# Deeper and re-split final summation (five load buffers, sums on Pool), with earlier expert-weight splitting and some shared-FFN residual work moved from Pool to DVE

A Trainium2 kernel in raw Bass, reviewed for correctness before it was run.

## The reference

~~~python
import numpy as np
import jax
import jax.numpy as jnp
def _softmax(x, axis=-1):
    return jax.nn.softmax(x, axis=axis)
def _gelu(x):
    return jax.nn.gelu(x, approximate=True)
def _silu(x):
    return jax.nn.silu(x)
def _sigmoid(x):
    return jax.nn.sigmoid(x)
def _layernorm(x, axis=-1, eps=1e-05):
    m = jnp.mean(x, axis=axis, keepdims=True)
    v = jnp.var(x, axis=axis, keepdims=True)
    return (x - m) / jnp.sqrt(v + eps)
def _scatter_add(tgt, idx, src, axis=0):
    return tgt.at[idx].add(src)
def _segment_sum(src, seg, n):
    return jax.ops.segment_sum(src, seg, n)
kernel_name = 'mk_adaln_ffn_d1_seqx_r8_a362b8'
def setup_inputs(seed: int=0):
    np.random.seed(seed)
    _w = jnp.asarray
    def _rec_inputs():
        import jax
        import jax.numpy as jnp
        _rk = jax.random.key(seed)
        x = -0.000125 + 0.9999 * jax.random.normal(jax.random.fold_in(_rk, 1), (128, 32, 256), jnp.float32)
        _lenS = 32 - jax.random.randint(jax.random.fold_in(_rk, 7), (128,), 0, max(1, 32 // 4) + 1, jnp.int32)
        _lenS2 = 32 - jax.random.randint(jax.random.fold_in(_rk, 8), (128,), 0, max(1, 32 // 4) + 1, jnp.int32)
        itok_B_0_7 = jax.random.randint(jax.random.fold_in(_rk, 11), (128,), 0, 8, jnp.int32)
        fside_8xS_0 = -0.00162727 + 0.0609077 * jax.random.normal(jax.random.fold_in(_rk, 12), (8, 32), jnp.float32)
        return (x, itok_B_0_7, fside_8xS_0)
    x, itok_B_0_7, fside_8xS_0 = _rec_inputs()
    def _L0_cond_setup():
        import jax, jax.numpy as jnp
        import numpy as np
        B, C, T = (64, 32, 256)
        D, N = (32, 8)
        key = jax.random.key(seed)
        k_x, k_s, k_w, k_b = jax.random.split(key, 4)
        scale = 1.0 / np.sqrt(C)
        x = jax.random.normal(k_x, (B, C, T), dtype=jnp.float32)
        subjects = jax.random.randint(k_s, (B,), 0, N, dtype=jnp.int64)
        weights = jax.random.normal(k_w, (N, C, D), dtype=jnp.float32) * scale
        bias = jax.random.normal(k_b, (N, D), dtype=jnp.float32) * scale
        return {'x': x, 'subjects': subjects, 'weights': weights, 'bias': bias}
    _L0_cond_all = _L0_cond_setup()
    _L0_cond_in = {k: v for k, v in _L0_cond_all.items() if k in ('weights',)}
    del _L0_cond_all
    def _L0_ffn_setup():
        import jax, jax.numpy as jnp
        import numpy as np
        B, T = (1, 64)
        DIM = 256
        MOE_INTER = 176
        N_EXPERTS = 64
        TOPK = 6
        N_SHARED = 2
        SHARED_INTER = N_SHARED * MOE_INTER
        CAPACITY = 128
        ROUTE_SCALE = 1.0
        key = jax.random.key(seed)
        ks = jax.random.split(key, 8)
        def w(k, shape, fan_in):
            return jax.random.normal(k, shape, jnp.float32) * fan_in ** (-0.5)
        return {'x': jax.random.normal(ks[0], (B, T, DIM), jnp.float32), 'gate_w': w(ks[1], (N_EXPERTS, DIM), DIM), 'w1': w(ks[2], (N_EXPERTS, MOE_INTER, DIM), DIM), 'w2': w(ks[3], (N_EXPERTS, DIM, MOE_INTER), MOE_INTER), 'w3': w(ks[4], (N_EXPERTS, MOE_INTER, DIM), DIM), 'sw1': w(ks[5], (SHARED_INTER, DIM), DIM), 'sw2': w(ks[6], (DIM, SHARED_INTER), SHARED_INTER), 'sw3': w(ks[7], (SHARED_INTER, DIM), DIM)}
    _L0_ffn_all = _L0_ffn_setup()
    _L0_ffn_in = {k: v for k, v in _L0_ffn_all.items() if k in ('gate_w', 'w1', 'w2', 'w3', 'sw1', 'sw2', 'sw3')}
    del _L0_ffn_all
    return {'x': x, 'itok_B_0_7': itok_B_0_7, 'fside_8xS_0': fside_8xS_0, 'L0_cond_weights': _L0_cond_in['weights'], 'L0_ffn_gate_w': _L0_ffn_in['gate_w'], 'L0_ffn_w1': _L0_ffn_in['w1'], 'L0_ffn_w2': _L0_ffn_in['w2'], 'L0_ffn_w3': _L0_ffn_in['w3'], 'L0_ffn_sw1': _L0_ffn_in['sw1'], 'L0_ffn_sw2': _L0_ffn_in['sw2'], 'L0_ffn_sw3': _L0_ffn_in['sw3']}
def reference(x, itok_B_0_7, fside_8xS_0, L0_cond_weights, L0_ffn_gate_w, L0_ffn_w1, L0_ffn_w2, L0_ffn_w3, L0_ffn_sw1, L0_ffn_sw2, L0_ffn_sw3):
    import jax
    import jax.numpy as jnp
    def _L0_cond_ref(x, subjects, weights, bias):
        import jax, jax.numpy as jnp
        import numpy as np
        B, C, T = (64, 32, 256)
        D, N = (32, 8)
        w = weights[subjects]
        b = bias[subjects]
        out = jnp.einsum('bct,bcd->bdt', x, w)
        out = out + b[:, :, None]
        return out
    def _L0_ffn_ref(x, gate_w, w1, w2, w3, sw1, sw2, sw3):
        import jax, jax.numpy as jnp
        import numpy as np
        B, T = (1, 64)
        DIM = 256
        MOE_INTER = 176
        N_EXPERTS = 64
        TOPK = 6
        N_SHARED = 2
        SHARED_INTER = N_SHARED * MOE_INTER
        CAPACITY = 128
        ROUTE_SCALE = 1.0
        Bb, Tt, D = x.shape
        xf = x.reshape(-1, D)
        N = xf.shape[0]
        logits = xf @ gate_w.T
        scores = jax.nn.softmax(logits, axis=-1)
        gate_vals, idx = jax.lax.top_k(scores, TOPK)
        gate_vals = gate_vals * ROUTE_SCALE
        E = gate_w.shape[0]
        fe = idx.reshape(-1)
        ft = jnp.repeat(jnp.arange(N), TOPK)
        onehot = (fe[:, None] == jnp.arange(E)[None, :]).astype(jnp.int32)
        pos = jnp.take_along_axis(jnp.cumsum(onehot, axis=0) - 1, fe[:, None], axis=1)[:, 0]
        keep = pos < CAPACITY
        buf = jnp.full((E, CAPACITY), N, dtype=jnp.int32)
        buf = buf.at[fe, pos].set(ft.astype(jnp.int32), mode='drop')
        xpad = jnp.concatenate([xf, jnp.zeros((1, D), xf.dtype)], axis=0)
        xe = xpad[buf]
        h = jax.nn.silu(jnp.einsum('ecd,eid->eci', xe, w1)) * jnp.einsum('ecd,eid->eci', xe, w3)
        ye = jnp.einsum('eci,edi->ecd', h, w2)
        pc = jnp.minimum(pos, CAPACITY - 1)
        op = ye[fe, pc] * keep[:, None].astype(ye.dtype)
        routed = (op * gate_vals.reshape(-1)[:, None]).reshape(N, TOPK, D).sum(axis=1)
        z = jax.nn.silu(xf @ sw1.T) * (xf @ sw3.T) @ sw2.T
        return (routed + z).reshape(Bb, Tt, D)
    x = x + _L0_ffn_ref(_L0_cond_ref(x, itok_B_0_7, L0_cond_weights, fside_8xS_0), L0_ffn_gate_w, L0_ffn_w1, L0_ffn_w2, L0_ffn_w3, L0_ffn_sw1, L0_ffn_sw2, L0_ffn_sw3)
    return x
_drawn_inputs = setup_inputs
def setup_inputs(seed=0):
    import zlib
    import numpy as np
    out = dict(_drawn_inputs(seed))
    spreads = {}
    factors = {}
    for name, (base, spread) in spreads.items():
        noise = np.random.default_rng([zlib.crc32(name.encode()), seed]).standard_normal(out[name].shape)
        drawn = base * np.exp(spread * noise) if base else spread * noise
        out[name] = jnp.asarray(drawn.astype(out[name].dtype))
    for name, factor in factors.items():
        out[name] = (out[name] * factor).astype(out[name].dtype)
    return out
~~~

## The kernel before

This version passed the check below.

Parts that the change does not touch are left out, as marked.

~~~python
import numpy as np
import concourse.bass as bass
from concourse import mybir
from contextlib import ExitStack
F32, I32, BF16, F16 = mybir.dt.float32, mybir.dt.int32, mybir.dt.bfloat16, mybir.dt.float16
F32R = mybir.dt.float32r
ACT, ALU, AX = mybir.ActivationFunctionType, mybir.AluOpType, mybir.AxisListType
B, C, T = 128, 32, 256
NSUB = 8
D = T
E, TOPK, INTER, CAP = 64, 6, 176, 128
SINTER = 2 * INTER
P = 128
N = B * C
NT = N // P
SPT = P // C
KD = D // P
GT = 4
NG = NT // GT
GTOK = GT * P
ROW = D + E
IH = INTER // 2
SCH = [(0, 128), (128, 128), (256, SINTER - 256)]
UNITS = 2 * len(SCH)
HTOK = GTOK // 2
EARLY = 5
NB = NG // 2
YSLOTS = 6
SPG = GTOK // C
SLOTS = 4
BUFS = 3
CW = C + 1
BIG = 3.0e38
GONE = -3.0e38
FLOOR = -87.3
UNCHOSEN = 64 * 128
HALF_N = N // 2
def wait(eng, sem, count):
    if not (isinstance(count, int) and count <= 0):
        eng.wait_ge(sem, count)
def wait_apart(eng, sem, count, passed):
    if not (isinstance(count, int) and count <= 0):
        eng.wait_ge(sem, count)
        eng.sem_inc(passed, 1)
def SLOT_OF(b, par):
    return (2 * b + par) % YSLOTS if isinstance(b, int) else b * -4 + (12 + par)
def build_adaln_moe(nc, x, subj, table, gate_t, w13_t, w2_t, sw13_t, sw2_t, out):
# ... lines 48 to 50 left out
    with ctx:
        def sb(name, shape, dt):
            return ctx.enter_context(nc.sbuf_tensor(name, shape, dt))
        def sem(name):
            return ctx.enter_context(nc.semaphore(name))
        rows_dram = nc.dram_tensor("rows_dram", (N, ROW), F32).ap()
        acc_dram = [nc.dram_tensor(f"acc{a}_dram", (N + CAP, D), F32).ap() for a in range(2)]
        rows_tiles = rows_dram.rearrange("(i p) n -> p i n", p=P)
        acc_tiles = [a[0:N, :].rearrange("(i p) n -> p i n", p=P) for a in acc_dram]
        x_all = sb("x_all", [P, NT, D], F32)
        yhi = sb("yhi", [P, KD, YSLOTS * GTOK], F32R)
        ylo = sb("ylo", [P, KD, YSLOTS * GTOK], F32R)
        sw13hi = sb("sw13hi", [P, KD, 2 * SINTER], F32R)
        sw13lo = sb("sw13lo", [P, KD, 2 * SINTER], F32R)
        sw2hi = sb("sw2hi", [P, len(SCH), D], F32R)
        sw2lo = sb("sw2lo", [P, len(SCH), D], F32R)
        gate_sb = sb("gate_sb", [P, KD, E], F32)
        subj_sb = sb("subj_sb", [P, B], I32)
        subj32 = sb("subj32", [P, B + 2 * SPG, 2], BF16)
        table_sb = sb("table_sb", [P, 2, CW], F32)
        tab3 = sb("tab3", [P, 2, 3, CW], BF16)
        tab_left = sb("tab_left", [P, 2, 2, CW], F32)
        rowdiff = sb("rowdiff", [P, 2, C], BF16)
        bias = sb("bias", [P, 2, GT], F32)
        wblk = sb("wblk", [P, 2, GT, P], F32)
        blocks = sb("blocks", [P, SPT, C], F32)
        ytr = sb("ytr", [P, GT, KD, P], F32)
        front = sb("front", [P, max(2 * GT * D + 2 * GTOK, SLOTS * (ROW + D) + 4 * P + 4 * INTER)], F32)
        yrow = front[:, 0:2 * GT * D].rearrange("p (a q n) -> p a q n", a=2, q=GT)
        sel = front[:, 2 * GT * D:2 * GT * D + 2 * GTOK].bitcast(BF16).rearrange("p (a h n) -> p a h n", a=2, h=2)
        def carve(start, *shape):
            size = int(np.prod(shape))
            names = "abc"[:len(shape)]
            v = front[:, start:start + size].rearrange(
                f"p ({' '.join(names)}) -> p {' '.join(names)}", **dict(zip(names, shape)))
            return v, start + size
        xe, at = carve(0, SLOTS, ROW)
        ey, at = carve(at, SLOTS, D)
        ehT, at = carve(at, 2, 2, P)
# ... lines 90 to 113 left out
        exp_h = sb("exp_h", [P, GT, 8], F16)
        back = sb("back", [P, 2 * GT * (P + 2 * E) * TOPK], F16)
        n_pos, n_exp = 2 * GT * P * TOPK, 2 * GT * E * TOPK
        onepos = back[:, 0:n_pos].rearrange("p (a q c k) -> p a q c k", a=2, q=GT, k=TOPK)
        oneexp = back[:, n_pos:n_pos + n_exp].rearrange("p (a q c k) -> p a q c k", a=2, q=GT, k=TOPK)
        payload = back[:, n_pos + n_exp:].rearrange("p (a q c k) -> p a q c k", a=2, q=GT, k=TOPK)
        n_sw13, n_sw2 = 2 * KD * 2 * SINTER, 2 * len(SCH) * D
        sw13 = back[:, 0:n_sw13].bitcast(F32).rearrange("p (k n) -> p k n", k=KD)
        sw2 = back[:, n_sw13:n_sw13 + n_sw2].bitcast(F32).rearrange("p (m n) -> p m n", m=len(SCH))
        acc_sb = [back[:, a * 2 * BUFS * GT * D:(a + 1) * 2 * BUFS * GT * D].bitcast(F32).rearrange("p (i q n) -> p i q n", i=BUFS, q=GT)
                  for a in range(2)]
        idxf = sb("idxf", [P, E], F32)
        empty = sb("empty", [P, E], F32)
        idx_read = sb("idx_read", [P, E], I32)
        idx_write = sb("idx_write", [P, E], I32)
        sg = sb("sg", [P, 2, HTOK], F32)
        hf = sb("hf", [P, 2, HTOK], F32)
        hThi = sb("hThi", [P, len(SCH), GTOK], F32R)
        hTlo = sb("hTlo", [P, len(SCH), GTOK], F32R)
        w13 = sb("w13", [P, SLOTS, KD, 2 * INTER], F32)
# ... lines 134 to 150 left out
        bank = [ctx.enter_context(nc.psum_tensor(f"bank{i}", [P, 512], F32)) for i in range(8)]
# ... lines 152 to 186 left out
        block = ctx.enter_context(nc.Block())
        def over_bodies(eng, body):
            body(0)
            body(1)
            with eng.Fori(2, NB) as b:
                body(b)
        def landed(e, slot):
            if isinstance(e, int):
                return ((e - SLOTS) // 2 + 1) * 16 if e >= SLOTS else 0
            return e * 8 - (SLOTS + slot % 2) * 8 + 16
        LATE = list(range(EARLY, NG))
        PAYS = {(NB - 1, 4): NG - 3, (NB, 0): NG - 2, (NB, 2): NG - 1}
        ORDER = [0, 1, 5, 2, 6, 7, 3, 4]
        AFTER = [(5, 5), (6, 1), (6, 3), (6, 5), (7, 1), (7, 4), (7, 5), None]
        @block.sync
        def _(sp):
            sp.dma_start(subj_sb[:, :], subj.to_broadcast([P, B])).then_inc(s["subj_in"], 16)
            sp.dma_start(table_sb[:, :, :], table.rearrange("(h p) w -> p h w", p=P)).then_inc(s["table_in"], 16)
            per = zeros.shape[1] // D
            acc_flat = [acc_dram[a][0:N, :].rearrange("(r p n) d -> r p (n d)", p=P, n=per) for a in range(2)]
            def load_group(g):
                sp.dma_start(x_all[:, g * GT:(g + 1) * GT, :], x_rows[:, g * GT:(g + 1) * GT, :]).then_inc(x_in[g % 2], 16)
            def store_scores(b):
                sp.wait_ge(s["score_done"], b + 1)
                sp.dma_start(rows_tiles[:, 2 * b * GT:2 * (b + 1) * GT, D:ROW],
                             scores.rearrange("p a q e -> p (a q) e")).then_inc(s["p_stored"], 16)
            def start_sum(g):
                sp.wait_ge(s["zadd_done"], g * 2 + 2)
                sp.dma_start(acc_tiles[0][:, g * GT:(g + 1) * GT, :], x_all[:, g * GT:(g + 1) * GT, :]).then_inc(s["acc_zero"], 16)
            load_group(0)
            load_group(1)
# ... lines 218 to 238 left out
            def load_w13(e, slot):
                wait(sp, s["wlo_done"], e - SLOTS + 1)
                sp.dma_start(w13[:, slot, :, :], w13_t[bass.ds(e, 1)].rearrange("a p k n -> p (a k) n")).then_inc(w13_in[slot], 16)
            def load_w2(e, slot):
                wait(sp, s["ey_done"], e - SLOTS + 1)
# ... lines 244 to 250 left out
                load_w13(SLOTS + slot, slot)
            with sp.Fori(1, E // SLOTS - 1) as it:
                for slot in range(SLOTS):
                    load_w2(it * SLOTS + slot, slot)
                    load_w13(it * SLOTS + (slot + 2), (slot + 2) % SLOTS)
            for e in range(E - SLOTS, E):
                load_w2(e, e % SLOTS)
                if e + 2 < E:
                    load_w13(e + 2, (e + 2) % SLOTS)
            for a in range(2):
                sp.wait_ge(acc_added[a], E // 2 * 16)
            def load_sums(n):
                g = ORDER[n]
                for a in range(2):
                    sp.dma_start(acc_sb[a][:, n % BUFS, :, :], acc_tiles[a][:, g * GT:(g + 1) * GT, :]).then_inc(acc_in[n % BUFS], 16)
            def store_result(g, tiles):
                i = g * GT + tiles[0]
                sp.dma_start(out_rows[:, i:i + len(tiles), :], x_all[:, i:i + len(tiles), :]).then_inc(s["out_stored"], 16)
            for n in range(BUFS):
                load_sums(n)
            for n in range(NG):
                sp.wait_ge(s["combined"], n + 1)
                if n + BUFS < NG:
                    load_sums(n + BUFS)
                if ORDER[n] < EARLY:
                    store_result(ORDER[n], range(GT))
                if n == NG - 4:
                    sp.wait_ge(s["zadd_done"], (LATE[0] + 1) * 2)
                    store_result(LATE[0], range(GT))
                if n == NG - 3:
                    sp.wait_ge(s["zadd_done"], (LATE[1] + 1) * 2)
                    store_result(LATE[1], range(GT))
            for h in range(2):
                sp.wait_ge(s["zadd_done"], (NG - 1) * 2 + h + 1)
                store_result(NG - 1, range(2 * h, 2 * h + 2))
            sp.wait_ge(s["out_stored"], (NG + 1) * 16)
        @block.gpsimd
        def _(pool):
            nc.gpsimd.memset(ident[:, :], 1.0)
            nc.gpsimd.memset(earlier[:, :], 1.0)
            nc.gpsimd.memset(mark[:, :], -float(UNCHOSEN))
            nc.gpsimd.memset(ones[:, :], 1.0)
            nc.gpsimd.memset(zeros_h[:, :], 0.0)
            nc.gpsimd.memset(zeros[:, :], 0.0)
            nc.gpsimd.iota(rowdiff[:, :, :], [[P, 2], [-1, C]], base=0, channel_multiplier=1, allow_small_or_imprecise_dtypes=True)
            nc.gpsimd.memset(carry[:, 0, :], 0.0)
            nc.gpsimd.memset(key[:, :, :, E:E + 2], BIG).then_inc(s["pool_const"], 1)
            pool.wait_ge(s["pool_const"], 1)
            nc.gpsimd.affine_select(out=ident[:, :], in_=ident[:, :], compare_op=ALU.is_equal, fill=0.0,
                                    base=0, pattern=[[-1, P]], channel_multiplier=1)
# ... lines 301 to 309 left out
            nc.gpsimd.iota(iota_c[:, :, :], [[1, P], [0, TOPK]], base=0, channel_multiplier=0,
                           allow_small_or_imprecise_dtypes=True).then_inc(s["consts"], 1)
            def left_of_h(g, u):
                m = SCH[u // 2][1]
                where = (slice(0, m), u // 2, slice((u % 2) * HTOK, (u % 2 + 1) * HTOK))
                pool.wait_ge(s["hThi_done"], g * UNITS + u + 1)
                nc.gpsimd.tensor_tensor(hTlo[where], hf[0:m, u % 2, :], hThi[where].bitcast(F32),
                                        ALU.subtract).then_inc(s["hTlo_done"], 1)
            def carry_of(g):
                pool.wait_ge(s["chosen_done"], g + 1)
                wait(pool, s["carry_done"], g)
                nc.gpsimd.tensor_tensor(pair[:, :, :], chosen[:, g * GT:g * GT + 2, :], chosen[:, g * GT + 2:g * GT + 4, :],
                                        ALU.add).then_inc(s["pair_done"], 1)
                pool.wait_ge(s["pair_done"], g + 1)
                nc.gpsimd.tensor_tensor(gsum[:, :], pair[:, 0, :], pair[:, 1, :], ALU.add).then_inc(s["gsum_done"], 1)
                pool.wait_ge(s["gsum_done"], g + 1)
                nc.gpsimd.tensor_tensor(carry[:, g + 1, :], carry[:, g, :],
                                        gsum[:, :], ALU.add).then_inc(s["carry_done"], 1)
            def scores_of(b):
                pool.wait_ge(s["recip_done"], b + 1)
                wait(pool, s["p_stored"], b * 16)
                nc.gpsimd.tensor_tensor(scores[:, :, :, :], exps[:, :, :, :],
                                        rsum[:, :, :].unsqueeze(3).to_broadcast([P, 2, GT, E]),
                                        ALU.mult).then_inc(s["score_done"], 1)
            def left_of_y(g, slot):
                pool.wait_ge(s["yhi_done"], g + 1)
                for k in range(KD):
                    where = (slice(None), k, slice(slot * GTOK, (slot + 1) * GTOK))
# ... lines 338 to 351 left out
                    left_of_y(b * 2, (b * 2) % YSLOTS)
                if shared:
                    left_of_h(b - 1, 3)
                    left_of_h(b - 1, 4)
                    left_of_h(b - 1, 5)
                if cond:
                    carry_of(b * 2)
                    left_of_y(b * 2 + 1, (b * 2 + 1) % YSLOTS)
            scores_of(NB - 1)
            for u in range(UNITS):
                left_of_h(NB, u)
            for par in range(2):
                pool.wait_ge(y_stored[par], NG // 2 * 16)
            pool.wait_ge(s["p_stored"], NB * 16)
            pool.wait_ge(s["idx_done"], 1)
            def gather(e, slot, rounds):
                if rounds is not None:
                    pool.wait_ge(s["xt_done"], e - SLOTS + 1)
                    pool.wait_ge(s["eh_done"], e - SLOTS + 1)
                wait_apart(pool, s["ri_done"], e + 1, s["pool_passed"])
                pool.indirect_dma_start(xe[:, slot, :], None, rows_dram, bass.IndirectOffsetOnAxis(ri[:, slot, 0:1], 0),
                                        bounds_check=N - 1, oob_is_err=False).then_inc(xe_in[slot], 16)
            def scatter(e, slot):
                a = slot % 2
                wait(pool, acc_added[a], (e - slot) // 2 * 16 + slot // 2 * 16 if isinstance(e, int) else e * 8 - a * 8)
                wait_apart(pool, s["wi_done"], e + 1, s["pool_passed"])
                wait_apart(pool, s["eyrow_done"], e + 1, s["pool_passed"])
                pool.indirect_dma_start(acc_dram[a], bass.IndirectOffsetOnAxis(wi[:, slot, 0:1], 0), ey[:, slot, :], None,
                                        bounds_check=N + CAP - 1, oob_is_err=True, compute_op=ALU.add).then_inc(acc_added[a], 16)
            for slot in range(SLOTS):
                gather(slot, slot, None)
            pool.wait_ge(s["acc_zero"], 2 * (NG + 1) * 16)
            for slot in range(SLOTS):
                gather(SLOTS + slot, slot, 1)
                scatter(slot, slot)
            with pool.Fori(1, E // SLOTS - 1) as it:
                for slot in range(SLOTS):
                    gather(it * SLOTS + (SLOTS + slot), slot, it + 1)
                    scatter(it * SLOTS + slot, slot)
            for slot in range(SLOTS):
                scatter(E - SLOTS + slot, slot)
            for n in range(NG):
                if ORDER[n] in LATE:
                    both = acc_sb[0][:, n % BUFS, :, :]
                    pool.wait_ge(acc_in[n % BUFS], (n // BUFS + 1) * 32)
                    nc.gpsimd.tensor_tensor(both, both, acc_sb[1][:, n % BUFS, :, :], ALU.add).then_inc(s["sum_done"], 1)
        @block.scalar
        def _(act):
            def load_table(function, before):
                wait(act, s["warm_done"], before)
                nc.scalar.activation(warm[:, :], zeros[:, 0:1], function).then_inc(s["warm_done"], 1)
            act.wait_ge(s["pool_const"], 1)
            load_table(ACT.Exp, 0)
            def round_shared_weights():
                act.wait_ge(s["sw_in"], 48)
                nc.scalar.copy(sw13hi[:, :, :], sw13[:, :, :])
                nc.scalar.copy(sw2hi[:, 0:2, :], sw2[:, 0:2, :])
                nc.scalar.copy(sw2hi[0:SCH[2][1], 2, :], sw2[0:SCH[2][1], 2, :]).then_inc(s["swhi_done"], 1)
            def take_rows(g, par, rounds):
                act.wait_ge(s["bias_done"], g + 1)
                wait(act, y_stored[par], rounds * 16)
                for q in range(GT):
                    act.wait_ge(s["y_done"], g * 2 + q // 2 + 1)
                    nc.scalar.activation(yrow[:, par, q, :], y_ps[q // 2][:, q % 2, :], ACT.Identity,
                                         bias=bias[:, par, q:q + 1]).then_inc(s["yrow_done"], 1)
            def take_yT(g):
                wait(act, s["lg_done"], g)
                wait(act, s["ylo_done"], g)
                for h in range(2):
                    act.wait_ge(s["yT_done"], g * 2 + h + 1)
                    nc.scalar.copy(ytr[:, 2 * h:2 * h + 2, :, :], yT_ps[h]).then_inc(s["ytr_done"], 1)
            def round_y(g, slot, b):
                act.wait_ge(s["ytr_done"], g * 2 + 2)
                wait(act, s["unit_done"], b * UNITS - UNITS)
                for k in range(KD):
                    last = nc.scalar.copy(yhi[:, k, bass.ds(slot * GTOK, GTOK)].rearrange("p (q c) -> p q c", q=GT), ytr[:, :, k, :])
# ... lines 428 to 434 left out
            def silu(g, u):
                m = SCH[u // 2][1]
                act.wait_ge(s["unit_done"], g * UNITS + u + 1)
                wait(act, s["hf_done"], g * UNITS + u - 1)
                nc.scalar.activation(sg[0:m, u % 2, :], unit_ps[u % 2][0:m, 0, :], ACT.Silu).then_inc(s["silu_done"], 1)
            def round_h(g, u):
                m = SCH[u // 2][1]
                act.wait_ge(s["hf_done"], g * UNITS + u + 1)
                wait(act, s["z_done"], g * 2)
                nc.scalar.copy(hThi[0:m, u // 2, (u % 2) * HTOK:(u % 2 + 1) * HTOK], hf[0:m, u % 2, :]).then_inc(s["hThi_done"], 1)
            def pay(r, par, tables=None):
                act.wait_ge(s["oneexp_done"], r + 1)
                wait(act, s["tab_done"], r - 1 if tables is None else tables)
                for q in range(GT):
                    last = nc.scalar.activation(payload[:, par, q, :, :], oneexp[:, par, q, :, :], ACT.Copy,
# ... lines 450 to 476 left out
                if shared:
                    round_h(b - 1, 4)
                    silu(b - 1, 5)
                round_y(b * 2 + 1, SLOT_OF(b, 1), b)
                if shared:
                    round_h(b - 1, 5)
                    pay(b * 2 - 2, 0)
                exp_of(b)
            over_bodies(act, body)
            for g in (NB - 1, NB):
                for u in range(UNITS):
                    silu(g, u)
                    if (g, u) in PAYS:
                        r = PAYS[g, u]
                        pay(r, r % 2)
                    round_h(g, u)
            def take_xT(e, slot):
                act.wait_ge(s["xt_done"], e + 1)
                wait(act, s["h_done"], e - 1)
                nc.scalar.copy(xeThi[slot % 2], xeT_ps[slot % 2]).then_inc(s["xhi_done"], 1)
            def round_w(e, slot, rounds):
                act.wait_ge(w13_in[slot], (rounds + 1) * 16)
                wait(act, s["h_done"], e - 1)
                nc.scalar.copy(w13hi[slot % 2], w13[:, slot, :, :]).then_inc(s["whi_done"], 1)
            def take_h(e, slot):
                act.wait_ge(s["h_done"], e + 1)
                wait(act, s["eh_done"], e - 1)
                nc.scalar.activation(eg[:, slot % 2, :], h_ps[slot % 2][:, 0:INTER], ACT.Silu).then_inc(s["eg_done"], 1)
            def take_y(e, slot):
                act.wait_ge(s["ey_done"], e + 1)
                wait(act, acc_added[slot % 2], landed(e, slot))
                nc.scalar.copy(ey[:, slot, :], ey_ps[slot % 2]).then_inc(s["eyrow_done"], 1)
            def steady(e, slot, rounds, more=True):
                take_xT(e + 1, slot + 1)
                take_h(e, slot)
                if more:
                    round_w(e + 2, (slot + 2) % SLOTS, rounds)
                take_y(e - 1, (slot - 1) % SLOTS)
            act.wait_ge(s["unit_done"], NB * UNITS)
            round_w(0, 0, 0)
            round_w(1, 1, 0)
            take_xT(0, 0)
            take_xT(1, 1)
            take_h(0, 0)
            round_w(2, 2, 0)
            for e in range(1, 1 + SLOTS):
                steady(e, e % SLOTS, (e + 2) // SLOTS)
            with act.Fori(1, (E - SLOTS) // SLOTS) as it:
                for j in range(SLOTS):
                    steady(it * SLOTS + (1 + j), (1 + j) % SLOTS, it + (3 + j) // SLOTS)
# ... lines 527 to 536 left out
        def _(dve):
# ... lines 538 to 543 left out
            nc.vector.memset(subj32[:, B:, :], 0.0)
            nc.vector.tensor_scalar(subj32[:, 0:B, :], subj_sb[:, :].unsqueeze(2).to_broadcast([P, B, 2]), float(C), None, ALU.mult).then_inc(s["subj32_done"], 1)
            dve.wait_ge(s["table_in"], 16)
            nc.vector.tensor_copy(tab3[:, :, 0, :], table_sb[:, :, :]).then_inc(s["tab3_done"], 1)
            dve.wait_ge(s["tab3_done"], 1)
            nc.vector.tensor_tensor(tab_left[:, 0, :, :], table_sb[:, :, :], tab3[:, :, 0, :], ALU.subtract).then_inc(s["tab_left_done"], 1)
            dve.wait_ge(s["tab_left_done"], 1)
            nc.vector.tensor_copy(tab3[:, :, 1, :], tab_left[:, 0, :, :]).then_inc(s["tab3_done"], 1)
            dve.wait_ge(s["tab3_done"], 2)
            nc.vector.tensor_tensor(tab_left[:, 1, :, :], tab_left[:, 0, :, :], tab3[:, :, 1, :], ALU.subtract).then_inc(s["tab_left_done"], 1)
            dve.wait_ge(s["tab_left_done"], 2)
            nc.vector.tensor_copy(tab3[:, :, 2, :], tab_left[:, 1, :, :]).then_inc(s["tab3_done"], 1)
# ... lines 556 to 637 left out
            def gated(g, u):
# ... lines 639 to 642 left out
                nc.vector.tensor_tensor(hf[0:m, u % 2, :], sg[0:m, u % 2, :], unit_ps[u % 2][0:m, 1, :],
                                        ALU.mult).then_inc(s["hf_done"], 1)
            def left_of_h(g, u):
                m = SCH[u // 2][1]
                where = (slice(0, m), u // 2, slice((u % 2) * HTOK, (u % 2 + 1) * HTOK))
                dve.wait_ge(s["hThi_done"], g * UNITS + u + 1)
                nc.vector.tensor_tensor(hTlo[where], hf[0:m, u % 2, :], hThi[where].bitcast(F32),
                                        ALU.subtract).then_inc(s["hTlo_done"], 1)
            def add_shared(g):
                for h in range(2):
                    dve.wait_ge(s["z_done"], g * 2 + h + 1)
                    xh = x_all[:, bass.ds(g * GT + 2 * h, 2), :]
                    nc.vector.tensor_tensor(xh, xh, z_ps[h], ALU.add).then_inc(s["zadd_done"], 1)
            dve.wait_ge(s["subj32_done"], 1)
            dve.wait_ge(s["pool_const"], 1)
            select(0)
            def split_shared_weights():
# ... lines 660 to 663 left out
                nc.vector.tensor_tensor(sw2lo[0:m2, 2, :], sw2[0:m2, 2, :], sw2hi[0:m2, 2, :].bitcast(F32),
                                        ALU.subtract).then_inc(s["swlo_done"], 1)
                dve.wait_ge(s["consts"], 1)
                nc.vector.tensor_copy(ids[:, :], ids_i[:, :]).then_inc(s["dve_const"], 1)
            def body(b):
# ... lines 669 to 682 left out
                    sums_of(b - 1)
                    gated(b - 1, 1)
                    slots_of(first - 2)
                    codes_of(first - 2)
                    gated(b - 1, 2)
                shifted_logits(first, 0, b)
                if shared:
                    one_hot_pos(first - 2, 0)
                    gated(b - 1, 3)
                    one_hot_exp(first - 2, 0)
                    slots_of(second - 2)
                    gated(b - 1, 4)
                    codes_of(second - 2)
                    gated(b - 1, 5)
                choose(first, 0)
                select(b + 1)
                shifted_logits(second, 1, b)
                if shared:
                    add_shared(b - 1)
            def read_index(e, slot, rounds):
                wait(dve, xe_in[slot], rounds * 16)
                nc.vector.tensor_copy(ri[:, slot, :], idx_read[:, bass.ds(e, 1)]).then_inc(s["ri_done"], 1)
            def write_index(e, slot):
                wait(dve, acc_added[slot % 2], landed(e, slot))
                nc.vector.tensor_copy(wi[:, slot, :], idx_write[:, bass.ds(e, 1)]).then_inc(s["wi_done"], 1)
            def indices():
                dve.wait_ge(s["tab_final"], 1)
                nc.vector.tensor_scalar(idxf[:, :], tab_ps, float(HALF_N), None, ALU.add).then_inc(s["idxf_done"], 1)
                nc.vector.tensor_scalar(empty[:, :], cnt_ps, iota_p[:, 0:1], dump_p[:, 0:1], ALU.is_le, ALU.mult).then_inc(s["empty_done"], 1)
                dve.wait_ge(s["idxf_done"], 1)
                nc.vector.tensor_copy(idx_read[:, :], idxf[:, :])
                dve.wait_ge(s["empty_done"], 1)
                nc.vector.tensor_tensor(idx_write[:, :], empty[:, :], idxf[:, :], ALU.add).then_inc(s["idx_done"], 1)
                dve.wait_ge(s["idx_done"], 1)
            over_bodies(dve, body)
# ... lines 718 to 738 left out
            one_hot_exp(NG - 1, 1)
            for u in range(1, 4):
                gated(g, u)
            indices()
            for e in range(SLOTS):
                read_index(e, e, 0)
            write_index(0, 0)
            for u in range(4, UNITS):
                gated(g, u)
            add_shared(g)
            def left_of_x(e, slot):
                dve.wait_ge(s["xhi_done"], e + 1)
                nc.vector.tensor_tensor(xeTlo[slot % 2], xeT_ps[slot % 2], xeThi[slot % 2].bitcast(F32),
                                        ALU.subtract).then_inc(s["xlo_done"], 1)
            def left_of_w(e, slot):
                dve.wait_ge(s["whi_done"], e + 1)
                nc.vector.tensor_tensor(w13lo[slot % 2], w13[:, slot, :, :], w13hi[slot % 2].bitcast(F32),
                                        ALU.subtract).then_inc(s["wlo_done"], 1)
            def score_h(e, slot):
                dve.wait_ge(s["eg_done"], e + 1)
                wait(dve, s["eht_done"], e - 1)
                nc.vector.scalar_tensor_tensor(eh[:, slot % 2, :], eg[:, slot % 2, :], xe[:, slot, bass.ds(e + D, 1)],
                                               h_ps[slot % 2][:, INTER:2 * INTER], ALU.mult, ALU.mult).then_inc(s["eh_done"], 1)
            def take_hT(e, slot):
                dve.wait_ge(s["eht_done"], e + 1)
                wait(dve, s["ey_done"], e - 1)
                nc.vector.tensor_copy(ehT[0:IH, slot % 2, :, :], ehT_ps[slot % 2]).then_inc(s["ehT_done"], 1)
            def steady(e, slot, rounds, more=True, next_x=True, next_w=True):
                take_hT(e - 1, (slot - 1) % SLOTS)
                if next_x:
                    left_of_x(e + 1, (slot + 1) % SLOTS)
                write_index(e, slot)
                score_h(e, slot)
                if next_w:
                    left_of_w(e + 2, (slot + 2) % SLOTS)
                if more:
                    read_index(e + SLOTS, slot, rounds + 1)
            left_of_w(0, 0)
            left_of_w(1, 1)
            left_of_x(0, 0)
            left_of_x(1, 1)
            score_h(0, 0)
            left_of_w(2, 2)
            read_index(SLOTS, 0, 1)
            for e in range(1, 1 + SLOTS):
                steady(e, e % SLOTS, e // SLOTS)
            with dve.Fori(1, (E - SLOTS) // SLOTS - 1) as it:
                for j in range(SLOTS):
                    e = 1 + j
                    steady(it * SLOTS + e, e % SLOTS, it + e // SLOTS)
            for e in range(E - 2 * SLOTS + 1, E):
                steady(e, e % SLOTS, e // SLOTS, e < E - SLOTS, e + 1 < E, e + 2 < E)
            take_hT(E - 1, (E - 1) % SLOTS)
            def combine(n):
                g = ORDER[n]
                mine = x_all[:, g * GT:(g + 1) * GT, :]
                first, second = acc_sb[0][:, n % BUFS, :, :], acc_sb[1][:, n % BUFS, :, :]
                if g < EARLY:
                    dve.wait_ge(acc_in[n % BUFS], (n // BUFS + 1) * 32)
                    nc.vector.tensor_tensor(mine, first, second, ALU.add).then_inc(s["combined"], 1)
                else:
                    dve.wait_ge(s["sum_done"], sum(i in LATE for i in ORDER[:n + 1]))
                    if AFTER[n][0] > g:
                        dve.wait_ge(s["zadd_done"], g * 2 + 2)
                    nc.vector.tensor_tensor(mine, mine, first, ALU.add).then_inc(s["combined"], 1)
            gated(EARLY, 0)
            left_of_h(EARLY, 0)
            for g in LATE:
                for u in range(1, UNITS):
                    gated(g, u)
                    left_of_h(g, u)
                    for n, after in enumerate(AFTER):
                        if after == (g, u):
                            combine(n)
                if g + 1 < NG:
                    gated(g + 1, 0)
                if AFTER[ORDER.index(g)][0] == g:
                    dve.wait_ge(s["combined"], ORDER.index(g) + 1)
                add_shared(g)
                if g + 1 < NG:
                    left_of_h(g + 1, 0)
            combine(NG - 1)
        @block.tensor
        def _(pe):
            mm = nc.tensor.matmul
            pe.wait_ge(s["pool_const"], 1)
            mm(tab_ps, zeros_h[:, :], zeros_h[:, 0:E], start=True, stop=False)
            def select_weights(g, par):
                pe.wait_ge(s["sel_done"], g + 1)
                wait(pe, s["ytr_done"], (g - par) * 2)
                for q in range(GT):
# ... lines 830 to 833 left out
                last.then_inc(s["selw_done"], 1)
            def rows(g, par, rounds):
                pe.wait_ge(s["wblk_done"], g + 1)
                pe.wait_ge(x_in[par], (rounds + 1) * 16)
                for h in range(2):
                    wait(pe, s["yrow_done"], g * GT + 2 * h - 2)
                    if par == 0:
                        wait(pe, s["zadd_done"], rounds * 2 + h - 3)
                    for q in range(2 * h, 2 * h + 2):
                        last = mm(y_ps[h][:, q % 2, :], wblk[:, par, q, :],
# ... lines 844 to 982 left out
            def up(e, slot):
                pe.wait_ge(s["xlo_done"], e + 1)
                pe.wait_ge(s["wlo_done"], e + 1)
                wait(pe, s["eh_done"], e - 1)
                n = 0
                i = slot % 2
                for k in range(KD):
                    for xt, wt in ((xeThi, w13hi), (xeThi, w13lo), (xeTlo, w13hi)):
                        last = mm(h_ps[i], xt[i][:, k, :], wt[i][:, k, :], start=(n == 0), stop=(n == 3 * KD - 1))
                        n += 1
                last.then_inc(s["h_done"], 1)
            def h_turn(e, slot):
                pe.wait_ge(s["eh_done"], e + 1)
# ... lines 996 to 998 left out
                last.then_inc(s["eht_done"], 1)
            def down_e(e, slot, rounds):
                pe.wait_ge(w2_in[slot], (rounds + 1) * 16)
                pe.wait_ge(s["ehT_done"], e + 1)
                wait(pe, s["eyrow_done"], e - 1)
                for k in range(2):
                    last = mm(ey_ps[slot % 2], ehT[0:IH, slot % 2, k, :], w2[:, slot, k, :], start=(k == 0), stop=(k == 1))
                last.then_inc(s["ey_done"], 1)
            def steady(e, slot, rounds_before, rounds_next):
                pe.wait_ge(xe_in[(slot + 1) % SLOTS], (rounds_next + 1) * 16)
                x_turn(e + 1, (slot + 1) % SLOTS)
                h_turn(e - 1, (slot - 1) % SLOTS)
                up(e, slot)
                down_e(e - 1, (slot - 1) % SLOTS, rounds_before)
            pe.wait_ge(s["hTlo_done"], EARLY * UNITS)
            pe.wait_ge(s["zadd_done"], EARLY * 2)
            pe.wait_ge(s["idx_done"], 1)
            for e in range(2):
                pe.wait_ge(xe_in[e], 16)
                x_turn(e, e)
            up(0, 0)
            for e in range(1, 1 + SLOTS):
                steady(e, e % SLOTS, (e - 1) // SLOTS, (e + 1) // SLOTS)
            with pe.Fori(1, (E - SLOTS) // SLOTS) as it:
                for j in range(SLOTS):
                    e = 1 + j
                    steady(it * SLOTS + e, e % SLOTS, it, it + (e + 1) // SLOTS)
            for e in range(E - SLOTS + 1, E - 1):
                steady(e, e % SLOTS, (e - 1) // SLOTS, (e + 1) // SLOTS)
            e = E - 1
            h_turn(e - 1, (e - 1) % SLOTS)
# ... lines 1030 to 1042 left out
def kernel(x, itok_B_0_7, fside_8xS_0, L0_cond_weights, L0_ffn_gate_w, L0_ffn_w1, L0_ffn_w2, L0_ffn_w3,
# ... lines 1044 to 1060 left out
    for name, a in lay.items():
        a = np.ascontiguousarray(a)
        arrays[name] = a
        aps[name] = nc.dram_tensor(name, a.shape, mybir.dt.from_np(a.dtype), kind="ExternalInput").ap()
    aps["out"] = nc.dram_tensor("out", (B, C, T), F32, kind="ExternalOutput").ap()
# ... lines 1066 to 1069 left out
~~~

## The change

The tail that adds the two expert accumulators to the result gets five load buffers instead of three. The two new ones are placed over the expert-phase scratch in `front`, and `subj_sb` moves into `front` to save space. Pool now does every accumulator sum, writing early groups straight into `x_all`, so DVE only adds the three late groups. At the start of the expert phase, the first two expert weights are rounded and split earlier, DVE takes the last two `left_of_h` units of group 4 so Pool can start gathering sooner, and PE starts on weaker waits.

~~~diff
--- before.py
+++ after.py
@@ -27,9 +27,9 @@
 NB = NG // 2
 YSLOTS = 6
 SPG = GTOK // C
 SLOTS = 4
-BUFS = 3
+BUFS = 5
 CW = C + 1
 BIG = 3.0e38
 GONE = -3.0e38
 FLOOR = -87.3
@@ -64,9 +64,8 @@
         sw13lo = sb("sw13lo", [P, KD, 2 * SINTER], F32R)
         sw2hi = sb("sw2hi", [P, len(SCH), D], F32R)
         sw2lo = sb("sw2lo", [P, len(SCH), D], F32R)
         gate_sb = sb("gate_sb", [P, KD, E], F32)
-        subj_sb = sb("subj_sb", [P, B], I32)
         subj32 = sb("subj32", [P, B + 2 * SPG, 2], BF16)
         table_sb = sb("table_sb", [P, 2, CW], F32)
         tab3 = sb("tab3", [P, 2, 3, CW], BF16)
         tab_left = sb("tab_left", [P, 2, 2, CW], F32)
@@ -74,10 +73,11 @@
         bias = sb("bias", [P, 2, GT], F32)
         wblk = sb("wblk", [P, 2, GT, P], F32)
         blocks = sb("blocks", [P, SPT, C], F32)
         ytr = sb("ytr", [P, GT, KD, P], F32)
-        front = sb("front", [P, max(2 * GT * D + 2 * GTOK, SLOTS * (ROW + D) + 4 * P + 4 * INTER)], F32)
+        front = sb("front", [P, max(2 * GT * D + 2 * GTOK, SLOTS * (ROW + D) + 4 * P + 4 * INTER, 4 * GT * D)], F32)
         yrow = front[:, 0:2 * GT * D].rearrange("p (a q n) -> p a q n", a=2, q=GT)
+        subj_sb = front[:, 2 * GT * D + 2 * GTOK:2 * GT * D + 2 * GTOK + B].bitcast(I32)
         sel = front[:, 2 * GT * D:2 * GT * D + 2 * GTOK].bitcast(BF16).rearrange("p (a h n) -> p a h n", a=2, h=2)
         def carve(start, *shape):
             size = int(np.prod(shape))
             names = "abc"[:len(shape)]
@@ -119,10 +119,12 @@
         payload = back[:, n_pos + n_exp:].rearrange("p (a q c k) -> p a q c k", a=2, q=GT, k=TOPK)
         n_sw13, n_sw2 = 2 * KD * 2 * SINTER, 2 * len(SCH) * D
         sw13 = back[:, 0:n_sw13].bitcast(F32).rearrange("p (k n) -> p k n", k=KD)
         sw2 = back[:, n_sw13:n_sw13 + n_sw2].bitcast(F32).rearrange("p (m n) -> p m n", m=len(SCH))
-        acc_sb = [back[:, a * 2 * BUFS * GT * D:(a + 1) * 2 * BUFS * GT * D].bitcast(F32).rearrange("p (i q n) -> p i q n", i=BUFS, q=GT)
-                  for a in range(2)]
+        in_back = 3
+        acc_sb = [[(back[:, (2 * i + a) * 2 * GT * D:(2 * i + a + 1) * 2 * GT * D].bitcast(F32) if i < in_back else
+                    front[:, (2 * (i - in_back) + a) * GT * D:(2 * (i - in_back) + a + 1) * GT * D]).rearrange("p (q n) -> p q n", q=GT)
+                   for i in range(BUFS)] for a in range(2)]
         idxf = sb("idxf", [P, E], F32)
         empty = sb("empty", [P, E], F32)
         idx_read = sb("idx_read", [P, E], I32)
         idx_write = sb("idx_write", [P, E], I32)
@@ -195,10 +197,15 @@
                 return ((e - SLOTS) // 2 + 1) * 16 if e >= SLOTS else 0
             return e * 8 - (SLOTS + slot % 2) * 8 + 16
         LATE = list(range(EARLY, NG))
         PAYS = {(NB - 1, 4): NG - 3, (NB, 0): NG - 2, (NB, 2): NG - 1}
-        ORDER = [0, 1, 5, 2, 6, 7, 3, 4]
-        AFTER = [(5, 5), (6, 1), (6, 3), (6, 5), (7, 1), (7, 4), (7, 5), None]
+        ORDER = [0, 5, 1, 6, 2, 7, 3, 4]
+        ADDS = {(6, 1): 5, (7, 1): 6, (7, 4): 7}
+        def free(eng, n):
+            if ORDER[n] in LATE:
+                eng.wait_ge(s["combined"], LATE.index(ORDER[n]) + 1)
+            else:
+                eng.wait_ge(s["sum_done"], n + 1)
         @block.sync
         def _(sp):
             sp.dma_start(subj_sb[:, :], subj.to_broadcast([P, B])).then_inc(s["subj_in"], 16)
             sp.dma_start(table_sb[:, :, :], table.rearrange("(h p) w -> p h w", p=P)).then_inc(s["table_in"], 16)
@@ -256,33 +263,34 @@
             for e in range(E - SLOTS, E):
                 load_w2(e, e % SLOTS)
                 if e + 2 < E:
                     load_w13(e + 2, (e + 2) % SLOTS)
+            def load_sum(n, a):
+                g = ORDER[n]
+                sp.dma_start(acc_sb[a][n % BUFS], acc_tiles[a][:, g * GT:(g + 1) * GT, :]).then_inc(acc_in[n % BUFS], 16)
+            def store_result(g, tiles=range(GT)):
+                if g in LATE:
+                    sp.wait_ge(s["combined"], LATE.index(g) + 1)
+                    sp.wait_ge(s["zadd_done"], g * 2 + tiles[-1] // 2 + 1)
+                else:
+                    sp.wait_ge(s["sum_done"], ORDER.index(g) + 1)
+                i = g * GT + tiles[0]
+                sp.dma_start(out_rows[:, i:i + len(tiles), :], x_all[:, i:i + len(tiles), :]).then_inc(s["out_stored"], 16)
             for a in range(2):
                 sp.wait_ge(acc_added[a], E // 2 * 16)
-            def load_sums(n):
-                g = ORDER[n]
+                for n in range(1 if a == 0 else BUFS):
+                    load_sum(n, a)
+                    if a == 1 and n > 0:
+                        load_sum(n, 0)
+            store_result(0)
+            for n, g in ((5, 1), (6, 5), (7, 2)):
+                free(sp, n - BUFS)
                 for a in range(2):
-                    sp.dma_start(acc_sb[a][:, n % BUFS, :, :], acc_tiles[a][:, g * GT:(g + 1) * GT, :]).then_inc(acc_in[n % BUFS], 16)
-            def store_result(g, tiles):
-                i = g * GT + tiles[0]
-                sp.dma_start(out_rows[:, i:i + len(tiles), :], x_all[:, i:i + len(tiles), :]).then_inc(s["out_stored"], 16)
-            for n in range(BUFS):
-                load_sums(n)
-            for n in range(NG):
-                sp.wait_ge(s["combined"], n + 1)
-                if n + BUFS < NG:
-                    load_sums(n + BUFS)
-                if ORDER[n] < EARLY:
-                    store_result(ORDER[n], range(GT))
-                if n == NG - 4:
-                    sp.wait_ge(s["zadd_done"], (LATE[0] + 1) * 2)
-                    store_result(LATE[0], range(GT))
-                if n == NG - 3:
-                    sp.wait_ge(s["zadd_done"], (LATE[1] + 1) * 2)
-                    store_result(LATE[1], range(GT))
+                    load_sum(n, a)
+                store_result(g)
+            for g in (6, 3, 4):
+                store_result(g)
             for h in range(2):
-                sp.wait_ge(s["zadd_done"], (NG - 1) * 2 + h + 1)
                 store_result(NG - 1, range(2 * h, 2 * h + 2))
             sp.wait_ge(s["out_stored"], (NG + 1) * 16)
         @block.gpsimd
         def _(pool):
@@ -357,9 +365,9 @@
                 if cond:
                     carry_of(b * 2)
                     left_of_y(b * 2 + 1, (b * 2 + 1) % YSLOTS)
             scores_of(NB - 1)
-            for u in range(UNITS):
+            for u in range(4):
                 left_of_h(NB, u)
             for par in range(2):
                 pool.wait_ge(y_stored[par], NG // 2 * 16)
             pool.wait_ge(s["p_stored"], NB * 16)
@@ -389,13 +397,13 @@
                     gather(it * SLOTS + (SLOTS + slot), slot, it + 1)
                     scatter(it * SLOTS + slot, slot)
             for slot in range(SLOTS):
                 scatter(E - SLOTS + slot, slot)
-            for n in range(NG):
-                if ORDER[n] in LATE:
-                    both = acc_sb[0][:, n % BUFS, :, :]
-                    pool.wait_ge(acc_in[n % BUFS], (n // BUFS + 1) * 32)
-                    nc.gpsimd.tensor_tensor(both, both, acc_sb[1][:, n % BUFS, :, :], ALU.add).then_inc(s["sum_done"], 1)
+            for n, g in enumerate(ORDER):
+                first, second = acc_sb[0][n % BUFS], acc_sb[1][n % BUFS]
+                pool.wait_ge(acc_in[n % BUFS], (n // BUFS + 1) * 32)
+                nc.gpsimd.tensor_tensor(first if g in LATE else x_all[:, g * GT:(g + 1) * GT, :], first, second,
+                                        ALU.add).then_inc(s["sum_done"], 1)
         @block.scalar
         def _(act):
             def load_table(function, before):
                 wait(act, s["warm_done"], before)
@@ -482,23 +490,26 @@
                     round_h(b - 1, 5)
                     pay(b * 2 - 2, 0)
                 exp_of(b)
             over_bodies(act, body)
+            def round_w(e, slot, rounds):
+                act.wait_ge(w13_in[slot], (rounds + 1) * 16)
+                wait(act, s["h_done"], e - 1)
+                nc.scalar.copy(w13hi[slot % 2], w13[:, slot, :, :]).then_inc(s["whi_done"], 1)
             for g in (NB - 1, NB):
                 for u in range(UNITS):
                     silu(g, u)
+                    if g == NB and u >= 4:
+                        act.wait_ge(s["unit_done"], NB * UNITS)
+                        round_w(u - 4, u - 4, 0)
                     if (g, u) in PAYS:
                         r = PAYS[g, u]
                         pay(r, r % 2)
                     round_h(g, u)
             def take_xT(e, slot):
                 act.wait_ge(s["xt_done"], e + 1)
                 wait(act, s["h_done"], e - 1)
                 nc.scalar.copy(xeThi[slot % 2], xeT_ps[slot % 2]).then_inc(s["xhi_done"], 1)
-            def round_w(e, slot, rounds):
-                act.wait_ge(w13_in[slot], (rounds + 1) * 16)
-                wait(act, s["h_done"], e - 1)
-                nc.scalar.copy(w13hi[slot % 2], w13[:, slot, :, :]).then_inc(s["whi_done"], 1)
             def take_h(e, slot):
                 act.wait_ge(s["h_done"], e + 1)
                 wait(act, s["eh_done"], e - 1)
                 nc.scalar.activation(eg[:, slot % 2, :], h_ps[slot % 2][:, 0:INTER], ACT.Silu).then_inc(s["eg_done"], 1)
@@ -511,11 +522,8 @@
                 take_h(e, slot)
                 if more:
                     round_w(e + 2, (slot + 2) % SLOTS, rounds)
                 take_y(e - 1, (slot - 1) % SLOTS)
-            act.wait_ge(s["unit_done"], NB * UNITS)
-            round_w(0, 0, 0)
-            round_w(1, 1, 0)
             take_xT(0, 0)
             take_xT(1, 1)
             take_h(0, 0)
             round_w(2, 2, 0)
@@ -688,18 +696,22 @@
                 shifted_logits(first, 0, b)
                 if shared:
                     one_hot_pos(first - 2, 0)
                     gated(b - 1, 3)
+                    slots_of(second - 2)
                     one_hot_exp(first - 2, 0)
-                    slots_of(second - 2)
                     gated(b - 1, 4)
                     codes_of(second - 2)
                     gated(b - 1, 5)
                 choose(first, 0)
                 select(b + 1)
                 shifted_logits(second, 1, b)
                 if shared:
                     add_shared(b - 1)
+            def left_of_w(e, slot):
+                dve.wait_ge(s["whi_done"], e + 1)
+                nc.vector.tensor_tensor(w13lo[slot % 2], w13[:, slot, :, :], w13hi[slot % 2].bitcast(F32),
+                                        ALU.subtract).then_inc(s["wlo_done"], 1)
             def read_index(e, slot, rounds):
                 wait(dve, xe_in[slot], rounds * 16)
                 nc.vector.tensor_copy(ri[:, slot, :], idx_read[:, bass.ds(e, 1)]).then_inc(s["ri_done"], 1)
             def write_index(e, slot):
@@ -744,17 +756,16 @@
                 read_index(e, e, 0)
             write_index(0, 0)
             for u in range(4, UNITS):
                 gated(g, u)
+                left_of_h(g, u)
+            left_of_w(0, 0)
+            left_of_w(1, 1)
             add_shared(g)
             def left_of_x(e, slot):
                 dve.wait_ge(s["xhi_done"], e + 1)
                 nc.vector.tensor_tensor(xeTlo[slot % 2], xeT_ps[slot % 2], xeThi[slot % 2].bitcast(F32),
                                         ALU.subtract).then_inc(s["xlo_done"], 1)
-            def left_of_w(e, slot):
-                dve.wait_ge(s["whi_done"], e + 1)
-                nc.vector.tensor_tensor(w13lo[slot % 2], w13[:, slot, :, :], w13hi[slot % 2].bitcast(F32),
-                                        ALU.subtract).then_inc(s["wlo_done"], 1)
             def score_h(e, slot):
                 dve.wait_ge(s["eg_done"], e + 1)
                 wait(dve, s["eht_done"], e - 1)
                 nc.vector.scalar_tensor_tensor(eh[:, slot % 2, :], eg[:, slot % 2, :], xe[:, slot, bass.ds(e + D, 1)],
@@ -772,10 +783,8 @@
                 if next_w:
                     left_of_w(e + 2, (slot + 2) % SLOTS)
                 if more:
                     read_index(e + SLOTS, slot, rounds + 1)
-            left_of_w(0, 0)
-            left_of_w(1, 1)
             left_of_x(0, 0)
             left_of_x(1, 1)
             score_h(0, 0)
             left_of_w(2, 2)
@@ -788,37 +797,28 @@
                     steady(it * SLOTS + e, e % SLOTS, it + e // SLOTS)
             for e in range(E - 2 * SLOTS + 1, E):
                 steady(e, e % SLOTS, e // SLOTS, e < E - SLOTS, e + 1 < E, e + 2 < E)
             take_hT(E - 1, (E - 1) % SLOTS)
-            def combine(n):
-                g = ORDER[n]
+            def combine(g):
                 mine = x_all[:, g * GT:(g + 1) * GT, :]
-                first, second = acc_sb[0][:, n % BUFS, :, :], acc_sb[1][:, n % BUFS, :, :]
-                if g < EARLY:
-                    dve.wait_ge(acc_in[n % BUFS], (n // BUFS + 1) * 32)
-                    nc.vector.tensor_tensor(mine, first, second, ALU.add).then_inc(s["combined"], 1)
-                else:
-                    dve.wait_ge(s["sum_done"], sum(i in LATE for i in ORDER[:n + 1]))
-                    if AFTER[n][0] > g:
-                        dve.wait_ge(s["zadd_done"], g * 2 + 2)
-                    nc.vector.tensor_tensor(mine, mine, first, ALU.add).then_inc(s["combined"], 1)
+                dve.wait_ge(s["sum_done"], ORDER.index(g) + 1)
+                wait(dve, s["zadd_done"], (g if g == NG - 1 else g + 1) * 2)
+                nc.vector.tensor_tensor(mine, mine, acc_sb[0][ORDER.index(g) % BUFS], ALU.add).then_inc(s["combined"], 1)
             gated(EARLY, 0)
             left_of_h(EARLY, 0)
             for g in LATE:
                 for u in range(1, UNITS):
                     gated(g, u)
                     left_of_h(g, u)
-                    for n, after in enumerate(AFTER):
-                        if after == (g, u):
-                            combine(n)
+                    if (g, u) in ADDS:
+                        combine(ADDS[g, u])
                 if g + 1 < NG:
                     gated(g + 1, 0)
-                if AFTER[ORDER.index(g)][0] == g:
-                    dve.wait_ge(s["combined"], ORDER.index(g) + 1)
+                if g == NG - 1:
+                    dve.wait_ge(s["combined"], len(LATE))
                 add_shared(g)
                 if g + 1 < NG:
                     left_of_h(g + 1, 0)
-            combine(NG - 1)
         @block.tensor
         def _(pe):
             mm = nc.tensor.matmul
             pe.wait_ge(s["pool_const"], 1)
@@ -1009,15 +1009,15 @@
                 x_turn(e + 1, (slot + 1) % SLOTS)
                 h_turn(e - 1, (slot - 1) % SLOTS)
                 up(e, slot)
                 down_e(e - 1, (slot - 1) % SLOTS, rounds_before)
-            pe.wait_ge(s["hTlo_done"], EARLY * UNITS)
-            pe.wait_ge(s["zadd_done"], EARLY * 2)
+            pe.wait_ge(s["hf_done"], EARLY * UNITS)
             pe.wait_ge(s["idx_done"], 1)
             for e in range(2):
                 pe.wait_ge(xe_in[e], 16)
                 x_turn(e, e)
             up(0, 0)
+            pe.wait_ge(s["zadd_done"], EARLY * 2)
             for e in range(1, 1 + SLOTS):
                 steady(e, e % SLOTS, (e - 1) // SLOTS, (e + 1) // SLOTS)
             with pe.Fori(1, (E - SLOTS) // SLOTS) as it:
                 for j in range(SLOTS):
~~~

## The check

The check is the build for the chip, then a run in the instruction-level simulator with its race detector on. The run must end, and the outputs must be finite and agree with the reference within bounds. The ways it can end:

A. it passes
B. a data race: two accesses to the same memory (SBUF, PSUM or DRAM) that nothing orders, a PSUM bank conflict among them
C. a semaphore race: a wait that different increments can meet, or an increment or clear that is not ordered with a wait and can change what the wait sees
D. deadlock or hang: instructions wait on each other for ever, whether the build finds the cycle, the simulator stops, or the run times out
E. NaN or inf turns up in an output or on the way
F. wrong values: finite, but they differ from the reference by more than the check allows
G. a read of memory that was never written or still holds another tile's data, or an access out of bounds
H. the build refuses the kernel: no space, an operand or instruction that the hardware rules do not allow, or a check of the builder such as low-precision accumulation
I. the chip stops the program with an error

## The review, before the run

**Final buffers.** `back` holds 12288 F16. Three buffer pairs end at (2·2+1+1)·2048 = 12288, an exact fit. `front` becomes 4096 F32, and buffers 3 and 4 cover 0..4096, over `xe`, `ey`, `ehT`, `eg` and `eh`. They load only after both `acc_added` waits reach 512. The last scatter waits `eyrow_done` 64, which follows `down_e(63)`, `take_hT(63)` and `score_h(63)`. Safe.

**`subj_sb`.** It sits at 3072..3200, after `sel`, which ends at 3072. DVE reads it long before the expert scratch lands there. Safe.

**`acc_in`.** Each buffer gets 32 per round. Pool waits 32 for n<5 and 64 for n=5..7. Reloads go through `free`: n=0 needs `sum_done` 1, n=1 needs `combined` 1, n=2 needs `sum_done` 3. `ADDS` runs 5, 6, 7, which matches `LATE.index`. Safe.

**Tail progress.** `combine(7)` needs `sum_done` 6. That needs load n=5, which SP issues right after `store_result(0)`. No cycle. Stores: seven whole groups plus two halves = 9 = NG+1.

**`x_all`.** Pool overwrites an early group only after its `acc_zero` wait, so `start_sum` has finished reading. Group 7 waits `combined` 3 before `add_shared`. Safe.

**Early weights.** `round_w(0)` now follows `silu(4,4)` and keeps the `unit_done` 24 wait. This is sound if `w13hi` lies over y slots 2 and 3. `left_of_w` now precedes `add_shared(4)`, so SP must load w13 0 and 1 before it blocks in `start_sum(4)`. Those lines are not shown, leaving a small deadlock risk.

**PE start.** `hf_done` 30 covers reads of the unit banks. `zadd_done` 10 is now waited after `up(0, 0)`, which is sound if `xeT_ps` and `h_ps[0]` avoid the z banks. `up(0, 0)` itself waits `xlo_done`, issued on DVE after `add_shared(4)`.

**DVE body.** Swapping `slots_of` and `one_hot_exp` is harmless if `exp_h` is written by `codes_of`.

**Space.** SBUF grows by 2304−512 = 1792 bytes per partition in an already full layout.

**Least trusted: `hTlo_done`.** Previously Pool made all 30 early increments, and DVE added its own only after the expert phase. Now Pool runs `for u in range(4): left_of_h(NB, u)`, giving increments 25..28. DVE runs `gated(g, u)` then `left_of_h(g, u)` for u=4,5. Two engines now raise one counter within one group.

`hf` has two halves, so `gated(4,5)` overwrites `hf[:, 1]`, which Pool's `left_of_h(4,3)` reads. The only plausible guard is a wait in `gated` on `hTlo_done` ≥ g·6+u−1 = 28; its wait lines are not shown.

By then `gated(4,4)` has proved only 27, that is, Pool units 0..2. DVE's own `left_of_h(4,4)` then adds one. So 28 can mean Pool's u=3, or DVE's u=4 with Pool's u=3 still outstanding.

Nothing else orders the two. Pool waits `hThi_done` 28 and DVE waits `hThi_done` 29. ACT issues `round_h(4,4)` without waiting for Pool. A PE wait on an intermediate count of 28 or 29 for the down projection would be ambiguous in the same way; the total of 30 is unambiguous.

In simulated time Pool probably finishes first, because `round_w(0)` sits between the two roundings, so the values may come out right. A detector that asks which increments can meet a wait should still object. If it does not, the overwrite of `hf[:, 1]` is the matching data race.

A separate semaphore for DVE's units, or a DVE wait for 28 before `left_of_h(4,4)`, would close it.

Chances: A 22%, B 10%, C 51%, D 6%, E 1%, F 3%, G 1%, H 5%, I 1%.

Forecast: C.

## The result

The version failed with a semaphore race.

~~~text
SemaphoreRace: DVE (I-1982) waits for semaphore $179 hTlo_done >= 28, which can be met by Pool (I-426) (incremented it to 28) and also by DVE (I-1979) (incremented it to 29): on hardware the wait may pass after either.
~~~

## The repair

A later version passed the same check. Against the failing version:

~~~diff
--- before.py
+++ after.py
@@ -751,18 +751,19 @@
             one_hot_exp(NG - 1, 1)
             for u in range(1, 4):
                 gated(g, u)
             indices()
             for e in range(SLOTS):
                 read_index(e, e, 0)
             write_index(0, 0)
             for u in range(4, UNITS):
                 gated(g, u)
+                dve.wait_ge(s["hTlo_done"], g * UNITS + 4)
                 left_of_h(g, u)
             left_of_w(0, 0)
             left_of_w(1, 1)
             add_shared(g)
             def left_of_x(e, slot):
                 dve.wait_ge(s["xhi_done"], e + 1)
                 nc.vector.tensor_tensor(xeTlo[slot % 2], xeT_ps[slot % 2], xeThi[slot % 2].bitcast(F32),
                                         ALU.subtract).then_inc(s["xlo_done"], 1)
             def score_h(e, slot):
~~~

## Why

**The fault.** The change splits one group's residual work between two engines that raise the same semaphore. Pool's last early loop shrinks to `for u in range(4):` with `left_of_h(NB, u)`. The DVE tail loop `for u in range(4, UNITS):` gains `left_of_h(g, u)` after `gated(g, u)`. Both versions of `left_of_h` end in `.then_inc(s["hTlo_done"], 1)`.

**The counts.** With UNITS = 6 and g = NB = 4, groups 0 to 3 account for 24 increments. Pool's units 0 to 3 of group 4 bring the count to 25, 26, 27 and 28. DVE's units 4 and 5 add the other two, to 29 and 30.

The message names a DVE wait for 28, a Pool increment to 28, and a DVE increment to 29 that precedes the wait. The DVE order in the loop is `gated(4, 4)`, `left_of_h(4, 4)`, `gated(4, 5)`, `left_of_h(4, 5)`. So the increment to 29 is that of `left_of_h(4, 4)`, and the wait sits in `gated(4, 5)`. Its line is left out above, but 28 = 4·6 + 5 − 1, one less than unit 5's index.

**Why it is ambiguous.** `hf` has two halves, indexed `u % 2`, so `gated(4, 5)` overwrites the half that Pool's `left_of_h(4, 3)` reads. A wait for 28 there means "unit 3's residual is done", provided only Pool has been counting.

By that point DVE has raised the count itself. If Pool has finished units 0 to 2 (27) and DVE adds one for unit 4, the semaphore also reads 28 while Pool may still be reading `hf[:, 1]`.

No printed line closes this. Pool waits for `hThi_done` 28 and DVE for `hThi_done` 29. ACT raises both with no printed wait for Pool's unit 3.

In the simulated run Pool reached 28 first and DVE then made it 29. The check stopped on what could happen, not on an order that was seen to go wrong.

**Why the earlier version passed.** Pool made all 30 increments for groups 0 to 4. DVE began its own only at `left_of_h(EARLY, 0)`, after the expert phase. PE entered that phase through `pe.wait_ge(s["hTlo_done"], EARLY * UNITS)`. Within a group, only one engine counted.

**The repair.** The single added line is `dve.wait_ge(s["hTlo_done"], g * UNITS + 4)`, before `left_of_h(g, u)`. On the trip u = 4 it waits for 28 before DVE has added anything to this group, so only Pool's fourth increment can meet it.

DVE's increment to 29 is then ordered after Pool's read of `hf[:, 1]`, and so is `gated(4, 5)`, which follows on the same engine. This is a cure: the overwrite itself is now ordered, and so is the semaphore. On the trip u = 5 the wait is already met and adds nothing.

It does not lock. Pool's unit 3 depends on `round_h(4, 3)`, which depends on `gated(4, 3)`, and DVE has issued that before this loop.

**What the repair leaves alone.** Every other line of the change stays: five buffers, `subj_sb` in `front`, Pool's sums, the early `round_w` and `left_of_w`, and PE's start on `hf_done`. The later version passed the check with all of them, so they do not fail it by themselves.

**Not settled.** The exact wait lines inside `gated` are left out. No run shows the failing order producing wrong values.

## On a chip

Yes, it could do harm: a wait on a count passes on the value, and the tool says that "on hardware the wait may pass after either". If Pool were late, `gated(4, 5)` could overwrite `hf[:, 1]` on partitions 0 to 95 under Pool's `left_of_h(4, 3)`, giving wrong residuals in `hTlo`, and so wrong results for group 4. This rests on the code, the tool message and the Trainium skill's big-picture page, which says engines run in parallel and are ordered only by semaphores; a chip run was not made.

## The review in hindsight

The forecast was right, and so was the place. The deciding step was to list who raises `hTlo_done` in group 4 and then ask what a count of 28 proves: "So 28 can mean Pool's u=3, or DVE's u=4 with Pool's u=3 still outstanding." The tool's message says the same.

The review derived the hidden wait from the reuse of `hf`'s two halves, and the message confirmed 28. It also judged that Pool would come first in simulated time, which fits the recorded order of 28 then 29. Its second suggestion, "a DVE wait for 28 before `left_of_h(4,4)`", is the repair that was made.

The other suspicions were closed, as far as this check goes, by the later version passing: the space in SBUF, the SP ordering before `start_sum(4)`, and the bank placement after `up(0, 0)`. The remark about a PE wait on an intermediate count was conditional, and no run above tests it.

One omission is small. The review did not say that the old handover from Pool to DVE was covered by `pe.wait_ge(s["hTlo_done"], EARLY * UNITS)`, a line this same change replaced.

## What to carry to other kernels

When part of a loop's work moves to another engine, list every engine that increments its completion semaphore, and check each intermediate count still waited on: it must be reachable by one set of increments only. A total that needs every increment stays clear if no later increment can come before it, but a count below it can be met by the wrong engine's work. One cure is to make the second engine wait, before its first increment, for the first engine's last one; check that this wait cannot lock, and follow that order through to the buffer the count protects.
